# A change to a kernel

A Trainium2 kernel in Tile. Each change is traced through the code before it is run; then its result is given, and at the end why.

## The inputs

From the reference program:

~~~python
kernel_name = 'mk_gps_d1_gnn_r32_6e814c'
~~~

The reference program's inputs, by name, type and shape:

~~~text
x: float32 [3125, 256]
src: int32 [50000]
dst: int32 [50000]
L0_gnn_W: float32 [8, 256, 256]
L0_gnn_att_src: float32 [8, 256]
L0_gnn_att_dst: float32 [8, 256]
L0_gnn_bias_gat: float32 [8, 256]
L0_gnn_gate_weights: float32 [8]
L0_gnn_ln_gamma: float32 [256]
L0_gnn_ln_beta: float32 [256]
L0_gnn_Wo: float32 [256, 256]
L0_gnn_bo: float32 [256]
L0_mix_w_norm1: float32 [256]
L0_mix_w_qkv: float32 [256, 768]
L0_mix_w_out: float32 [256, 256]
L0_mix_b_out: float32 [256]
L0_mix_w_norm2: float32 [256]
L0_ffn_gate_w: float32 [256, 16]
L0_ffn_gate_b: float32 [16]
L0_ffn_w1: float32 [16, 256, 512]
L0_ffn_b1: float32 [16, 512]
L0_ffn_w2: float32 [16, 512, 256]
L0_ffn_b2: float32 [16, 256]
L0_ffn_gamma: float32 [256]
L0_ffn_beta: float32 [256]
~~~

## The kernel

This version passes the check below. Parts that the changes do not touch are left out, as marked.

~~~python
import math
from contextlib import ExitStack
import numpy as np
import concourse.bass as bass
import concourse.tile as tile
from concourse import mybir
from concourse._compat import with_exitstack
F32 = mybir.dt.float32
F16 = mybir.dt.float16
BF16 = mybir.dt.bfloat16
I32 = mybir.dt.int32
U16 = mybir.dt.uint16
AF = mybir.ActivationFunctionType
ALU = mybir.AluOpType
AX = mybir.AxisListType
PSUM = bass.MemoryType.PSUM
DRAM = bass.MemoryType.DRAM
N = 3125
D = 256
H = 8
E = 50000
P = 128
NT = 25
NPAD = NT * P
ROW = 528
F8 = mybir.dt.float8e4
ER, EC = 125, 400
SPAD = 32
SLEN = 51328
NX = 16
# ... lines 31 to 37 stand in the diff
def _windows(sig=4.0, head=256, c_head=8, c_tail=2):
    wins, a = [], 0
    while a < N:
        c, end = (c_head, head) if a < head else (c_tail, N)
        b = a + 1
        while b < end:
            m = E * (math.sqrt((b + 1) / N) - math.sqrt(a / N))
# ... lines 45 to 47 left out
        wins.append((a, b - a, c))
# ... lines 49 to 57 left out
class Plan:
    def __init__(self):
# ... lines 60 to 62 left out
        nodes = np.zeros((P, NT, 4), np.float32)
        p = np.arange(P)
        for t in range(NT):
            n = t * P + p
            nodes[:, t, 0] = np.where(n < N, n, 1e6)
        nodes[:, :, 2] = 1e6
        rows = np.zeros((NT, 3, 2, P), np.float32)
        rows[:, 1] = 1.0
        rows[:, 2, 1] = np.where(np.arange(NPAD).reshape(NT, P) < N, 0.0, 1e5)
        for (n0, nw, c) in wins:
            for j in range(nw):
                t, q = divmod(n0 + j, P)
                rows[t, 2, 1, q] = j
                nodes[q, t, 2] = c * P
# ... lines 77 to 81 left out
        self.rows = rows
        self.nodes = nodes
        self.jb, self.jb_at, self.jw = [], {}, []
# ... lines 85 to 102 left out
        self.jb = np.ascontiguousarray(np.stack(self.jb, 1))
# ... lines 104 to 150 left out
    return bass.AP(tensor=ap.tensor, offset=ap.offset, ap=[[0, n]] + [list(d) for d in ap.ap])
class Kern:
    def __init__(self, ctx, tc, A, out, dbg=None):
        self.ctx, self.tc, self.nc, self.A, self.out = ctx, tc, tc.nc, A, out
        self.uid = 0
    def pool(self, name, bufs=1, space=None, ctx=None, side=None):
        kw = {} if space is None else {"space": space}
        if side is not None:
            kw["side"] = side
        if space is not DRAM:
            kw["reuse_waits"] = "tile"
        return (ctx or self.ctx).enter_context(self.tc.tile_pool(name=name, bufs=bufs, **kw))
    def t(self, pool, shape, dt, tag, bufs=None):
        self.uid += 1
        kw = {} if bufs is None else {"bufs": bufs}
        return pool.tile(list(shape), dt, tag=tag, name=f"{tag}_{self.uid}", **kw)
    def iotaf(self, pool, shape, pattern, base, mult, tag):
        r = self.t(pool, shape, F32, tag)
        self.nc.gpsimd.iota(r, pattern=pattern, base=base, channel_multiplier=mult,
                            allow_small_or_imprecise_dtypes=True)
        return r
# ... lines 172 to 183 left out
    def split(self, hi, lo, src):
        nc = self.nc
        nc.scalar.activation(hi, src, AF.Copy)
        nc.vector.tensor_tensor(lo, src, hi, ALU.subtract)
    def three(self, ps, lh, rh, first=True, last=True):
# ... lines 189 to 195 left out
    def rows3(self, name, parts, scale):
        nc, sp = self.nc, self.sp
        n = sum(p[1] for p in parts)
        r = self.t(sp, [1, n], F32, "row_" + name)
        at = 0
        for ap, k, mem in parts:
            if mem:
                nc.sync.dma_start(r[:, at:at + k], ap[None, :])
            else:
                nc.vector.tensor_copy(r[:, at:at + k], ap)
            at += k
        if scale != 1.0:
            nc.vector.tensor_scalar(r, r, scale, None, ALU.mult)
        out = self.t(self.cp, [3, n], F16, "rows_" + name)
        for k in range(3):
            h = self.t(sp, [1, n], F16, f"row_{name}{k}")
            nc.vector.tensor_copy(h, r)
            if k < 2:
                nc.vector.tensor_tensor(r, r, h, ALU.subtract)
            nc.sync.dma_start(out[k:k + 1], h)
        return out
    def addrow(self, ps, m, row, start, stop, scaled=False):
        one = self.one64 if scaled else self.one3
        self.nc.tensor.matmul(ps, lhsT=one[:, :m], rhs=row, start=start, stop=stop)
    def consts(self):
        nc = self.nc
        cp = self.cp = self.pool("const")
        jp = self.t(cp, [P, P], I32, "jp")
        nc.gpsimd.iota(jp, pattern=[[1, P]], base=0, channel_multiplier=-1)
        self.id16 = self.t(cp, [P, P], F16, "id16")
        nc.vector.tensor_scalar(self.id16, jp, 0.0, None, ALU.is_equal)
        self.id32 = self.t(cp, [P, P], F32, "id32")
        nc.vector.tensor_scalar(self.id32, jp, 0.0, None, ALU.is_equal)
        self.iota = self.t(cp, [P, 1024], F16, "iota")
        nc.gpsimd.iota(self.iota, pattern=[[1, 1024]], base=0, channel_multiplier=0,
                       allow_small_or_imprecise_dtypes=True)
        self.ones32 = self.t(cp, [P, P], F32, "ones32")
        nc.vector.memset(self.ones32, 1.0)
        self.one3 = self.t(cp, [3, P], F16, "one3")
# ... lines 235 to 240 stand in the diff
        nc.sync.dma_start(self.tcol, self.A["c_tcol"])
        self.jw = self.t(cp, list(PLAN.jw.shape), F16, "jw")
        nc.sync.dma_start(self.jw, self.A["c_jw"])
    def gate(self):
        nc, A = self.nc, self.A
        sp = self.sp
# ... lines 247 to 249 left out
        nc.vector.tensor_reduce(m, g, AX.X, ALU.max)
        nc.vector.tensor_scalar(g, g, m, None, ALU.subtract)
        s = self.t(sp, [P, 1], F32, "gs")
        nc.scalar.activation(g, g, AF.Exp)
        nc.vector.tensor_reduce(s, g, AX.X, ALU.add)
        nc.vector.reciprocal(s, s)
        self.gw = self.t(self.cp, [P, H], F32, "gwn")
        nc.vector.tensor_scalar(self.gw, g, s, None, ALU.mult)
        lane = self.t(sp, [P, P // H, H], F32, "lanem")
        nc.vector.tensor_tensor(lane, self.gw[:, None, :].to_broadcast([P, P // H, H]),
                                self.id32.rearrange("p (a b) -> p a b", b=H), ALU.mult)
        self.glane = self.t(self.cp, [P, 1], F32, "glane")
        nc.vector.tensor_reduce(self.glane, lane.rearrange("p a b -> p (a b)"), AX.X, ALU.add)
        nc.vector.tensor_scalar(self.glane, self.glane, WS, None, ALU.mult)
# ... lines 264 to 266 left out
        nc.vector.tensor_scalar(gh, self.glane[:H], 1.0 / WS, None, ALU.mult)
        ps = self.t(self.psA, [P, 2 * D], F32, "psA")
        nc.tensor.matmul(ps[:1, :D], lhsT=gh, rhs=bg, start=True, stop=True)
        self.grow = self.rows3("gb", [(ps[:1, :D], D, False)], WS)
    def weights(self):
        nc, A = self.nc, self.A
        sp = self.sw
# ... lines 274 to 276 left out
        nc.vector.tensor_scalar(att, att, WS, None, ALU.mult)
        pt = self.t(self.psA, [P, 2 * D], F32, "psA")
        for b in range(2):
            nc.tensor.transpose(pt[:, b * 16:(b + 1) * 16], att[:, b * P:(b + 1) * P], self.id32[:16, :16])
# ... lines 281 to 309 left out
    def weights2(self):
        nc, A = self.nc, self.A
        sp, wp, cp = self.sp, self.wp, self.cp
        wn1 = self.t(sp, [P, 2], F32, "wn1")
        nc.sync.dma_start(wn1, A["L0_mix_w_norm1"].rearrange("(a p) -> p a", p=P))
        nc.vector.tensor_scalar(wn1, wn1, WS, None, ALU.mult)
        for a in range(2):
# ... lines 317 to 319 left out
            self.split(self.wq[:, 0, a], self.wq[:, 1, a], w)
        self.wout = self.t(wp, [P, 2, D], F32, "wout")
        nc.sync.dma_start(self.wout, A["L0_mix_w_out"].rearrange("(a p) d -> p a d", p=P))
        self.w2row = self.t(cp, [P, D], F32, "w2row")
        nc.sync.dma_start(self.w2row, bc(A["L0_mix_w_norm2"]))
        self.bm = self.t(cp, [P, P + 4], F32, "bm")
# ... lines 326 to 333 left out
        for a in range(2):
            ps = self.t(self.psA, [P, 2 * D], F32, "psA")
            for b in range(2):
                nc.tensor.transpose(ps[:, b * P:(b + 1) * P], wo[:, b, a * P:(a + 1) * P], self.id32)
            raw = self.t(sp, [P, D], F32, "woraw", bufs=2)
            nc.scalar.activation(raw, ps[:, :D], AF.Copy)
# ... lines 340 to 345 left out
        self.growb = self.rows3("g", [(A["L0_ffn_gate_b"], NX, True)], WS)
        gw = self.t(sp, [P, 2, NX], F32, "fgw")
        nc.sync.dma_start(gw, A["L0_ffn_gate_w"].rearrange("(a p) e -> p a e", p=P))
        nc.vector.tensor_scalar(gw, gw, WS, None, ALU.mult)
        self.fgw = self.t(wp, [P, 2, 2, NX], F16, "fgwhl")
        nc.vector.tensor_copy(self.fgw[:, 0], gw)
        nc.vector.tensor_tensor(self.fgw[:, 1], gw, self.fgw[:, 0], ALU.subtract)
        self.b2 = self.t(wp, [NX, D], F32, "b2")
        nc.sync.dma_start(self.b2, A["L0_ffn_b2"])
# ... lines 355 to 366 stand in the diff
        self.xn32 = self.t(dp, [NPAD, D], F32, "xn32")
# ... lines 368 to 376 stand in the diff
        sp = self.sp
        self.asd = self.t(self.cp, [P, NT, 2, 16], F16, "asd")
        self.r1 = self.t(self.cp, [P, 2, NT], F32, "r1")
        CH = 5
        x = self.t(sp, [P, NT, D], F32, "xall")
        rest = N - (NT - 1) * P
# ... lines 383 to 387 left out
        nc.sync.dma_start(x[:rest, NT - 1], A["x"][(NT - 1) * P:N])
# ... lines 389 to 400 left out
        for c0 in range(0, NT, CH):
            xn = x[:, c0:c0 + CH]
            for i in range(CH):
                t = c0 + i
                if i % 2:
                    nc.scalar.activation(xn[:, i], xn[:, i], AF.Identity, scale=rs[:, 0, t:t + 1], bias=nb[:, t:t + 1])
# ... lines 407 to 409 left out
            self.split(tr[:, :, 0:D], tr[:, :, D:2 * D], xn)
            xT = self.t(self.xp, [P, CH, 4, P], F16, "xT", bufs=3)
            for i in range(0, CH, 2):
                k = min(2, CH - i)
                pt = self.t(self.psZ, [P, 2, 4, P], F16, "psZ")
# ... lines 415 to 456 left out
        ps = self.t(self.psA, [P, 2 * D], F32, "psA")
# ... lines 458 to 462 left out
        nc.scalar.activation(q2, ps, AF.Relu, scale=r1p)
        nc.scalar.activation(e2, ps, AF.Relu, scale=r1n)
# ... lines 465 to 467 left out
        ps = self.t(self.psA, [P, 2 * D], F32, "psA")
# ... lines 469 to 474 left out
        ps = self.t(self.psA, [P, 2 * D], F32, "psA")
# ... lines 476 to 487 left out
        nc, A, sp = self.nc, self.A, self.sp
# ... lines 489 to 498 left out
    def edges(self):
        nc, A = self.nc, self.A
        sp, cp = self.sp, self.cp
# ... lines 502 to 526 left out
        for t in range(NT):
# ... lines 528 to 534 left out
            if t % 5 in (1, 3):
                nc.scalar.activation(junk, pr[:, :EC], AF.Sign, scale=-1.0, bias=nhalf[:, t:t + 1],
                                     accum_out=c2[:, t:t + 1])
                sgn = c2[:, t:t + 1]
                nc.vector.tensor_scalar(sgn, sgn, float(EC), 0.5, ALU.add, ALU.mult)
            else:
                nc.vector.tensor_scalar(junk, pr[:, :EC], nval[:, t:t + 1], 0.0, ALU.is_lt, ALU.add,
                                        accum_out=c2[:, t:t + 1])
# ... lines 543 to 545 left out
        ps = self.t(self.psS, [P, 2 * D], F32, "psS")
# ... lines 547 to 559 left out
        ps = self.t(self.psS, [P, 2 * D], F32, "psS")
# ... lines 561 to 573 left out
        nc, A, sp = self.nc, self.A, self.sp
# ... lines 575 to 581 left out
        nc, sp = self.nc, self.sp
# ... lines 583 to 591 left out
    def scan_rows(self, gi):
# ... lines 593 to 602 left out
        jb = self.t(hp, [P, nk, P], F16, "jb", bufs=2)
# ... lines 604 to 621 left out
    def merge_batch(self, b):
# ... lines 623 to 628 left out
        for gi, base in gs:
# ... lines 630 to 632 left out
            C = g[0][2]
# ... lines 634 to 641 left out
        ps = self.t(self.psS, [P, 2 * D], F32, "psS")
# ... lines 643 to 650 left out
        nc.gpsimd.indirect_dma_start(out=gi32[:nt], out_offset=None, in_=self.srcp,
                                     in_offset=bass.IndirectOffsetOnAxis(ap=bti[:nt], axis=1))
# ... lines 653 to 668 left out
        ps = self.t(self.psS, [P, 512], F32, "psS")
# ... lines 670 to 675 left out
        for gi, base in gs:
            self.tiles[gi] = (si, dl, base)
    def gather(self, gi):
        nc = self.nc
        g = PLAN.groups[gi]
        C, W = g[0][2], len(g)
        S = C * W
        si, dl, base = self.tiles[gi]
        asc = self.t(self.gp, [P, C, 2, W, H], F16, "asc", bufs=2)
        xg = []
        for s in range(S):
            if s % GC == 0:
                xg.append(self.t(self.gp, [P, GC, ROW], F16, "xg"))
            ins = nc.gpsimd.indirect_dma_start(
                out=xg[-1][:, s % GC], out_offset=None, in_=self.tab,
                in_offset=bass.IndirectOffsetOnAxis(ap=si[:, base + s:base + s + 1], axis=0))
            if s % GC == GC - 1 or s == S - 1:
                w0, wn = s // GC * GC // C, (s % GC + 1) // C
# ... lines 694 to 698 left out
    def group(self, gi, xg, asc):
# ... lines 700 to 702 left out
        C, W = g[0][2], len(g)
# ... lines 704 to 709 left out
        si, dl, base = self.tiles[gi]
# ... lines 711 to 719 left out
        fb = self.t(sc, [P, cap], F32, "fb")
# ... lines 721 to 736 left out
        neg = self.t(sc, [P, cap + 1], BF16, "neg")
# ... lines 738 to 761 left out
        for w, (n0, nw, _) in enumerate(g):
# ... lines 763 to 802 left out
        ps = self.t(self.psP, [P, D], F32, "psP")
        self.three(ps, [(zt[:, 0, a, h], zt[:, 1, a, h]) for a in range(2) for h in range(H)],
                   [(self.whl[:, a, h, 0], self.whl[:, a, h, 1]) for a in range(2) for h in range(H)], last=False)
        self.addrow(ps, P, self.grow, False, True, scaled=True)
# ... lines 807 to 818 left out
    def flush(self):
        if self.half:
            (self.held if self.tp is None else self.later).append((self.token(self.half, self.xx, self.rr), 13))
            self.half = []
    def beside(self, n=None):
        while (n is None or n > 0) and (self.later or self.active):
            while self.later and len(self.active) < 2:
                self.active.append(self.later.pop(0)[0])
            piece = self.active.pop(0)
            self.stages -= 1
            try:
                next(piece)
                self.active.append(piece)
# ... lines 832 to 835 left out
        if not self.later and not self.active:
            self.stages = 0
# ... lines 838 to 845 left out
    def normal(self, pool, out, x, mv, rs, k, tag):
# ... lines 847 to 849 left out
        for i in range(k):
            nc.scalar.activation(out[:, i], x[:, i], AF.Identity, scale=rs[:, i:i + 1], bias=nb[:, i:i + 1])
    def token(self, ts, xx, r):
        nc, tp = self.nc, self.tp
        k = len(ts)
        ms = [min(P, N - t * P) for t in ts]
        x = self.t(tp, [P, 2, D], F32, "kX", bufs=3)
        qT = self.t(tp, [P, 2, D], F32, "kA", bufs=3)
        for i, t in enumerate(ts):
            if ms[i] < P:
                nc.gpsimd.memset(x[:, i], 0.0)
# ... lines 861 to 867 stand in the diff
            ps = self.t(self.psA, [P, 2, D], F32, "psA")
            for a in range(2):
# ... lines 870 to 872 left out
            pss.append(ps)
        nc.vector.reciprocal(z[:, :k], z[:, :k])
        for i in range(k):
            nc.vector.tensor_tensor(at[:, i].rearrange("p (a h d) -> p a h d", a=2, h=4),
                                    pss[i][:, :, :P].rearrange("p a (h d) -> p a h d", h=4),
                                    z[:, i].unsqueeze(3).to_broadcast([P, 2, 4, 32]), ALU.mult)
        yield
        aT = self.turn32(at, k)
        yield
        ps = self.t(self.psA, [P, 2, D], F32, "psA")
# ... lines 883 to 894 left out
        for i in range(k):
            nc.scalar.activation(sq[:, i], h[:, i], AF.Square, accum_out=sm[:, i:i + 1])
# ... lines 897 to 909 left out
        ps = self.t(self.psA, [P, 2, D], F32, "psA")
# ... lines 911 to 915 left out
        for i, t in enumerate(ts):
            nc.sync.dma_start(self.out[t * P:t * P + ms[i]], h[:ms[i], i])
# ... lines 918 to 920 left out
        re = self.t(tp, [P, 2], F32, "k_re")
        nc.vector.tensor_scalar(ve[:, :k], mv[:, :k, 1], 1e-5, None, ALU.add)
# ... lines 923 to 937 stand in the diff
        ps = self.t(self.psA, [P, 2, D], F32, "psA")
        for i in range(k):
# ... lines 940 to 943 left out
        nc.scalar.activation(l[:, :k], ps[:, :k, :NX], AF.Copy, scale=1.0 / WS)
        m8 = self.t(tp, [P, 2, 8], F32, "k_m8")
        i8 = self.t(tp, [P, 2, 8], mybir.dt.uint32, "k_i8")
        for i in range(k):
            nc.vector.max(m8[:, i], l[:, i])
# ... lines 949 to 964 stand in the diff
        nc.vector.tensor_tensor(os_[:, :k], o2[:, :k, 0], o2[:, :k, 1], ALU.add)
        yield
        pc = self.t(self.psA, [P, 2, D], F32, "psA")
        rk = self.t(tp, [P, 2, NX], F32, "k_rk")
        for i in range(k):
            m = ms[i]
            nc.tensor.matmul(pc[:, i, :NX], lhsT=self.tri[:m, :P], rhs=os_[:m, i], start=True, stop=True)
            nc.tensor.matmul(pc[:, i, NX:2 * NX], lhsT=self.tri[:m, P:], rhs=os_[:m, i], start=True, stop=True)
        for i in range(k):
            nc.vector.tensor_tensor(rk[:, i], pc[:, i, :NX], self.carry, ALU.add)
# ... lines 975 to 996 stand in the diff
        for i in range(k):
            nc.tensor.transpose(pb[:NX, i, :P], rw[:, i], self.id32)
        wT = self.t(tp, [NX, 2, P], F32, "k_wT")
        nc.scalar.activation(wT[:, :k], pb[:NX, :k, :P], AF.Copy)
# ... lines 1001 to 1005 left out
        for i, t in enumerate(ts):
            nc.sync.dma_start(self.xb[t * P:(t + 1) * P], f[:, i])
    def turn32(self, src, k):
        nc = self.nc
        ps = self.t(self.psA, [P, 2, D], F32, "psA")
        for i in range(k):
            for a in range(2):
                nc.tensor.transpose(ps[:, i, a * P:(a + 1) * P], src[:, i, a * P:(a + 1) * P], self.id32)
        out = self.t(self.tp, [P, 2, 2, P], F32, "kC", bufs=3)
        nc.scalar.activation(out[:, :k].rearrange("p i a b -> p i (a b)"), ps[:, :k], AF.Copy)
# ... lines 1016 to 1100 stand in the diff
            w = self.t(wp, [P, 4 * D], F32, "wef")
            nc.sync.dma_start(w.rearrange("p (a f) -> p a f", a=a), A[name][e].rearrange("(a p) f -> p a f", p=P))
            h = self.t(wp, [P, 2, 4 * D], F16, "weh")
            nc.scalar.activation(h[:, 0], w, AF.Copy, scale=WS)
            nc.vector.scalar_tensor_tensor(h[:, 1], w, WS, h[:, 0], ALU.mult, ALU.subtract)
            nc.sync.dma_start(self.we[e].rearrange("p (k m f) -> p k m f", k=2, m=2)[:, :, k], h)
# ... lines 1107 to 1117 stand in the diff
        for j in range(4):
            nc.tensor.transpose(pt[:, j], xs[:, j * P:(j + 1) * P], self.id16)
        xT = self.t(ip, [P, 4, P], F16, "i_xT", bufs=2)
        nc.scalar.activation(xT, pt, AF.Copy)
        ph = self.t(self.psH, [P, 4, P], F32, "psH")
        for b in range(4):
            self.three(ph[:, b],
                       [(w[:, 0, a * FF + b * P:a * FF + (b + 1) * P], w[:, 1, a * FF + b * P:a * FF + (b + 1) * P])
                        for a in range(2)],
# ... lines 1127 to 1149 stand in the diff
        full = (r1 - r0) // P
        rest = r1 - r0 - full * P
        def rows(eng, src, tag, at=0):
            v = self.t(lp, [P, k, D], F32, tag)
            if rest:
                nc.gpsimd.memset(v[:, full], 0.0)
                eng.dma_start(v[:rest, full], src[at + r0 + full * P:at + r1])
# ... lines 1157 to 1166 stand in the diff
            nc.vector.bn_stats(st[:, i], xb[:, i])
            nc.vector.bn_aggr(mv[:, i], st[:, i])
        ve = self.t(lp, [P, k], F32, "l_ve")
        rs = self.t(lp, [P, k], F32, "l_rs")
        nb = self.t(lp, [P, k], F32, "l_nb")
# ... lines 1172 to 1178 stand in the diff
        nc.gpsimd.tensor_tensor(o, o, self.fbet[:, None, :].to_broadcast([P, k, D]), ALU.add)
        nc.gpsimd.dma_start(out=self.out[r0:r0 + full * P].rearrange("(c p) d -> p c d", p=P), in_=o[:, :full],
                            accum_op=ALU.add)
        if rest:
            nc.gpsimd.dma_start(out=self.out[r0 + full * P:r1], in_=o[:rest, full], accum_op=ALU.add)
    def ffn(self):
        nc = self.nc
        with ExitStack() as s:
            self.psX = self.pool("psX", bufs=2, space=PSUM, ctx=s)
# ... lines 1188 to 1200 stand in the diff
                if i:
                    self.item_out(i - 1, *last)
                last = cur
        with ExitStack() as s:
            self.lp = self.pool("last", bufs=2, ctx=s)
            self.fgam = self.t(self.lp, [P, D], F32, "fgam", bufs=1)
            self.fbet = self.t(self.lp, [P, D], F32, "fbet", bufs=1)
# ... lines 1208 to 1211 left out
    def gnn(self):
        batch_of = {gi: b for b, gs in enumerate(PLAN.batches) for gi, _ in gs}
        ng = len(PLAN.groups)
        nh = sum(g[0][2] > 2 for g in PLAN.groups)
# ... lines 1216 to 1222 stand in the diff
            self.psZ = self.pool("psZ", bufs=2, space=PSUM, ctx=s)
            ph = s.enter_context(ExitStack())
            self.psA = self.pool("psA", bufs=2, space=PSUM, ctx=ph)
            self.psK = self.pool("psK", space=PSUM, ctx=ph)
# ... lines 1227 to 1234 left out
            with ExitStack() as s2:
# ... lines 1236 to 1243 left out
                self.table()
                self.misfits()
# ... lines 1246 to 1252 stand in the diff
            self.mx = self.pool("mixp", bufs=2, ctx=right, side="right")
            head = s.enter_context(ExitStack())
            self.scp = self.pool("scoreh", ctx=head)
            merged, got, mixed, split = -1, {}, 0, 0
            for gi in range(ng + ahead):
# ... lines 1258 to 1265 left out
                if gi <= nh:
                    n = NT - len(mix)
                    self.later += mix[:-(-NT * (gi + 1) // (nh + 1)) - n]
                    del mix[:-(-NT * (gi + 1) // (nh + 1)) - n]
                    self.stages = 3 * len(self.later) + len(self.active)
                    if gi == 0:
                        self.beside()
                if gi > nh:
                    for _ in range(2):
                        if split < NX:
                            self.split_expert(split)
                            split += 1
                if gi >= ahead:
                    self.group(gi - ahead, *got.pop(gi - ahead))
                    if gi - ahead == nh - 1:
# ... lines 1281 to 1283 left out
                        ph.close()
                        self.psA = self.pool("psA", bufs=3, space=PSUM, ctx=ph)
                        self.scp = self.pool("score", ctx=s)
                        self.rq = self.pool("queue", bufs=2, ctx=right, side="right")
                        self.tp = self.pool("tok", bufs=2, ctx=right, side="right")
                        self.ep = self.pool("expert", ctx=right, side="right")
                        self.later += self.held
# ... lines 1291 to 1306 left out
    def general(self):
        nc, tc, A = self.nc, self.tc, self.A
        HALF, CK = NPAD // 2, 400
        agg = self.t(self.dp, [NPAD, D], F32, "agg")
        with ExitStack() as s:
            g1 = self.pool("gen1", ctx=s)
            g2 = self.pool("gen2", ctx=s)
            pc = self.pool("psC", space=PSUM, ctx=s)
            pw = self.pool("psW", bufs=2, space=PSUM, ctx=s)
            ei = self.t(g1, [ER, 2, EC], I32, "g_ei")
            nc.sync.dma_start(ei[:, 0], A["src"].rearrange("(p q) -> p q", q=EC))
            nc.sync.dma_start(ei[:, 1], A["dst"].rearrange("(p q) -> p q", q=EC))
            ef = self.t(g1, [ER, 2, EC], F32, "g_ef")
            nc.vector.tensor_copy(ef, ei)
            io = self.t(g1, [P, NPAD], F32, "g_io")
            nc.gpsimd.iota(io, pattern=[[1, NPAD]], base=0, channel_multiplier=0,
                           allow_small_or_imprecise_dtypes=True)
            own = self.t(g1, [P, NT], F32, "g_own")
            nc.gpsimd.iota(own, pattern=[[P, NT]], base=0, channel_multiplier=1,
                           allow_small_or_imprecise_dtypes=True)
            d0 = self.t(g1, [P, NT], F32, "g_d0")
            nc.gpsimd.iota(d0, pattern=[[P, NT]], base=0, channel_multiplier=0,
                           allow_small_or_imprecise_dtypes=True)
# ... lines 1330 to 1353 left out
            neg = self.t(g1, [P, NPAD], F32, "g_neg")
            col = self.t(g1, [P, 4], F32, "g_col")
            with tc.For_i(0, NT, 1) as d:
# ... lines 1357 to 1377 left out
                nc.vector.tensor_scalar(neg, cnt, 0.5, -BIGF, ALU.is_lt, ALU.mult)
                adc = self.t(g2, [P, 1, H], F32, "g_adc")
                nc.vector.tensor_copy(adc, ad[:, bass.ds(d, 1)])
                po = self.t(pc, [P, 512], F32, "psC0")
                for h in range(H):
                    for k in range(0, NPAD, 512):
                        n = min(512, NPAD - k)
# ... lines 1385 to 1388 left out
                    nc.vector.tensor_tensor(sc, sc, neg, ALU.add)
                    nc.vector.tensor_reduce(col[:, 0:1], sc, AX.X, ALU.max)
                    nc.vector.tensor_scalar(sc, sc, col[:, 0:1], None, ALU.subtract)
                    nc.scalar.activation(sc, sc, AF.Exp)
                    nc.vector.tensor_tensor(sc, sc, cnt, ALU.mult)
                    nc.vector.tensor_reduce(col[:, 1:2], sc, AX.X, ALU.add)
# ... lines 1395 to 1397 left out
                    for t in range(NT):
                        ps = self.t(pw, [P, 512], F32, "psW")
                        nc.tensor.transpose(ps[:, :P], sc[:, t * P:(t + 1) * P], self.id32)
                        aT = self.t(g2, [P, P], F32, "g_aT", bufs=2)
                        nc.scalar.activation(aT, ps[:, :P], AF.Copy)
                        nc.tensor.matmul(pz[:, :D], lhsT=aT, rhs=xn[:, t], start=(t == 0), stop=(t == NT - 1))
                    z = self.t(g2, [P, D], F32, "g_z")
                    nc.vector.tensor_copy(z, pz[:, :D])
                    for a in range(2):
                        ps = self.t(pw, [P, 512], F32, "psW")
                        nc.tensor.transpose(ps[:, :P], z[:, a * P:(a + 1) * P], self.id32)
                        zT = self.t(g2, [P, P], F32, "g_zT", bufs=2)
                        nc.scalar.activation(zT, ps[:, :P], AF.Copy)
                        nc.tensor.matmul(po[:, :D], lhsT=zT, rhs=W[:, a, h], start=(h == 0 and a == 0),
                                         stop=(h == H - 1 and a == 1))
                o = self.t(g2, [P, D], F32, "g_o")
                nc.vector.tensor_copy(o, po[:, :D])
                nc.sync.dma_start(agg.rearrange("(t p) d -> t p d", p=P)[bass.ds(d, 1)].rearrange("a p d -> (a p) d"), o)
        with ExitStack() as s:
# ... lines 1417 to 1427 stand in the diff
                ps = self.t(self.psA, [P, 2 * D], F32, "psA")
                self.addrow(ps[:, :D], P, self.grow, True, True, scaled=True)
                nc.vector.tensor_tensor(r, r, ps[:, :D], ALU.add)
                self.aggregated(t, r, 1.0 / (WS * WS))
# ... lines 1432 to 1435 left out
    def run(self):
        self.consts()
        self.dp = self.pool("dram", space=DRAM)
# ... lines 1439 to 1444 left out
_INS = ["x", "src", "dst", "L0_gnn_W", "L0_gnn_att_src", "L0_gnn_att_dst", "L0_gnn_bias_gat",
        "L0_gnn_gate_weights", "L0_gnn_ln_gamma", "L0_gnn_ln_beta", "L0_gnn_Wo", "L0_gnn_bo",
        "L0_mix_w_norm1", "L0_mix_w_qkv", "L0_mix_w_out", "L0_mix_b_out", "L0_mix_w_norm2",
        "L0_ffn_gate_w", "L0_ffn_gate_b", "L0_ffn_w1", "L0_ffn_b1", "L0_ffn_w2", "L0_ffn_b2",
# ... lines 1449 to 1452 left out
def kernel(**inputs):
# ... lines 1454 to 1456 left out
    arrays, A = {}, {}
    for name in _INS:
        arrays[name] = np.ascontiguousarray(np.asarray(inputs[name]))
    for name, a in CONSTS.items():
        arrays[name] = a
    for name, a in arrays.items():
        A[name] = nc.dram_tensor(name, a.shape, mybir.dt.from_np(a.dtype), kind="ExternalInput").ap()
    out = nc.dram_tensor("out", (N, D), F32, kind="ExternalOutput").ap()
# ... lines 1465 to 1468 left out
~~~

## The check

Each version is built for the chip and then run in the instruction-level simulator with its race detector on. The run must end, and the outputs must be finite and agree with the reference within bounds. A version can fail by a data race, a semaphore race, a deadlock, NaN or inf, wrong values, a read of memory that it has not written, or a refusal by the build. The simulator fills memory that was never written with NaN and refuses most reads of bytes that still belong to an earlier tile. Tile gives a tile its slot at its first write; tiles of one tag take their slots in the order in which the code first writes them, while other ready work may be reordered; a deadlock over slots is found when the kernel is built. The race detector takes semaphore waits and drains, with what follows from them, as order. Queue order serves between TensorE's matmuls and transposes, except in the row-tile case below; on another engine it does not order a compute instruction's write after an earlier compute instruction's read, whatever the distance. It also counts as data races, when nothing orders them, two engines on one PSUM bank and 32-partition quadrant, reads included; two matmuls from different row tiles of one tiling mode into one bank and quadrant; and two Pool instructions in which different Q7 cores both read or both write the same 16 partitions, the cores being counted from each operand's start partition. A wait on an engine's compute instruction covers its earlier compute instructions. Most reads of SBUF or PSUM bytes last written under another tensor's name are refused, padding included.

## Change 1, to the kernel above

~~~diff
--- before.py
+++ after.py
@@ -31,7 +31,9 @@
 FF = 512
 CAPX = NT * P
 NI = 64
-PTR = NX * CAPX + P
+TMID = 1562
+FROW = 2 * D + 6
+EROW = 16 * D + 8
 BIGF = 1e30
 WS = 64.0
 GC = 8
@@ -235,6 +237,9 @@
         nc.vector.memset(self.one3, 1.0)
         self.one64 = self.t(cp, [3, P], F16, "one64")
         nc.vector.memset(self.one64, WS)
+        self.pcol = self.iotaf(cp, [P, 3], [[0, 3]], 0, 1, "pcol")
+        nc.vector.tensor_scalar(self.pcol[:, 1:2], self.pcol[:, 0:1], float(NPAD), None, ALU.add)
+        nc.vector.tensor_scalar(self.pcol[:, 2:3], self.pcol[:, 1:2], -1.0, None, ALU.mult)
         self.nodes = self.t(cp, [P, NT, 4], F32, "nodes")
         nc.sync.dma_start(self.nodes, self.A["c_nodes"])
         self.tcol = self.t(cp, list(PLAN.tcol.shape), F32, "tcol")
@@ -355,12 +360,14 @@
         self.tri = self.t(cp, [P, 2 * P], F16, "tri")
         nc.sync.dma_start(self.tri, A["c_tri"])
         self.carry = self.t(cp, [P, NX], F32, "carry")
-        self.ebase = self.iotaf(cp, [P, NX], [[CAPX, NX]], 0, 0, "ebase")
-        nc.vector.tensor_copy(self.carry, self.ebase)
-        self.tokid = self.iotaf(cp, [P, NT, 2], [[P, NT], [CAPX, 2]], 0, 1, "tokid")
-        neg = self.t(sp, [P, 2 * PTR // P], F32, "ptneg")
-        nc.gpsimd.memset(neg, -1.0)
-        nc.sync.dma_start(self.pt.rearrange("a (p q) -> (a p) q", p=P), neg)
+        nc.vector.memset(self.carry, 0.0)
+        self.tokv = self.iotaf(cp, [P, NT], [[P, NT]], -TMID, 1, "tokv")
+        self.one = self.t(cp, [P, NT + 1, 2, NX], F16, "one")
+        self.rank = self.t(cp, [P, NT + 1, 2], F32, "rank")
+        self.order = []
+        z = self.t(sp, [P, D], F32, "xbz")
+        nc.gpsimd.memset(z, 0.0)
+        nc.sync.dma_start(self.xb[NPAD:], z)
     def tables(self):
         dp = self.dp
         self.tab = self.t(dp, [N, ROW], F16, "tab")
@@ -368,9 +375,8 @@
         self.xTd = self.t(dp, [NT, P, 4 * P], F16, "xTd")
         self.srcp = self.t(dp, [1, SLEN], I32, "srcp")
         self.qT = self.t(dp, [NT, P, D], F32, "qT")
-        self.xf = self.t(dp, [N, 2 * D], F16, "xf")
-        self.xb = self.t(dp, [NPAD, D], F32, "xb")
-        self.pt = self.t(dp, [1, 2 * PTR], F32, "pt")
+        self.xf = self.t(dp, [N, FROW], F16, "xf")
+        self.xb = self.t(dp, [NPAD + P, D], F32, "xb")
         self.we = self.t(dp, [NX, P, 16 * D], F16, "we")
     def table(self):
         nc, A = self.nc, self.A
@@ -861,7 +867,7 @@
             nc.sync.dma_start(x[:ms[i], i], self.A["x"][t * P:t * P + ms[i]])
             nc.sync.dma_start(qT[:, i], self.qT[t])
         yield
-        at = self.t(tp, [P, 2, D], F32, "kB", bufs=3)
+        at = self.t(tp, [P, 2, D], F32, "kB", bufs=2)
         z = self.t(tp, [P, 2, 2, 4], F32, "k_z")
         pss = []
         for i in range(k):
@@ -923,15 +929,13 @@
         self.rsqrt(tp, re[:, :k], ve[:, :k])
         f = self.t(tp, [P, 2, D], F32, "kX", bufs=3)
         self.normal(tp, f, h, mv, re, k, "k_b")
-        fr = self.t(tp, [P, 2, 2, D], F16, "kB", bufs=3)
-        self.split(fr[:, :k, 0], fr[:, :k, 1], f[:, :k])
-        for i, t in enumerate(ts):
-            nc.sync.dma_start(self.xf[t * P:t * P + ms[i]], fr[:ms[i], i].rearrange("p a d -> p (a d)"))
+        fr = self.t(tp, [P, 2, FROW], F16, "kF", bufs=2)
+        self.split(fr[:, :k, :D], fr[:, :k, D:2 * D], f[:, :k])
         yield
         pt = self.t(self.psA, [P, 8, P], F16, "psA")
         for i in range(k):
             for j in range(4):
-                nc.tensor.transpose(pt[:, 4 * i + j], fr[:, i, j // 2, (j % 2) * P:(j % 2 + 1) * P], self.id16)
+                nc.tensor.transpose(pt[:, 4 * i + j], fr[:, i, j * P:(j + 1) * P], self.id16)
         fT = self.t(tp, [P, 8, P], F16, "kC", bufs=3)
         nc.scalar.activation(fT[:, :4 * k], pt[:, :4 * k], AF.Copy)
         yield
@@ -949,16 +953,22 @@
             nc.vector.max_index(i8[:, i], m8[:, i], l[:, i])
         i2 = self.t(tp, [P, 2, 2], F32, "k_i2")
         nc.vector.tensor_copy(i2[:, :k], i8[:, :k, :2])
-        g2 = self.t(tp, [P, 2, 2, 2], F32, "k_g2")
-        w0, w1 = g2[:, :k, 0, 1], g2[:, :k, 1, 1]
+        g2 = self.t(tp, [P, 2, 2], F32, "k_g2")
+        w0, w1 = g2[:, :k, 0], g2[:, :k, 1]
         nc.vector.tensor_tensor(w1, m8[:, :k, 1], m8[:, :k, 0], ALU.subtract)
         nc.scalar.activation(w1, w1, AF.Exp)
         nc.vector.tensor_scalar(w0, w1, 1.0, None, ALU.add)
         nc.vector.reciprocal(w0, w0)
         nc.vector.tensor_tensor(w1, w1, w0, ALU.mult)
+        gx = fr[:, :, 2 * D:2 * D + 6].bitcast(F32)
+        nc.vector.tensor_copy(gx[:, :k, 0], i2[:, :k, 0])
+        nc.vector.tensor_scalar(gx[:, :k, 2], w1, 1.0 / (WS * WS), None, ALU.mult)
+        nc.vector.scalar_tensor_tensor(gx[:, :k, 1], w0, 1.0 / (WS * WS), gx[:, :k, 2], ALU.mult, ALU.subtract)
         for i, t in enumerate(ts):
-            nc.scalar.activation(g2[:, i, :, 0], self.tokid[:, t], AF.Copy)
-        o2 = self.t(tp, [P, 2, 2, NX], F16, "k_o2")
+            nc.sync.dma_start(self.xf[t * P:t * P + ms[i], :2 * D + 6], fr[:ms[i], i, :2 * D + 6])
+        at = len(self.order)
+        self.order += ts
+        o2 = self.one[:, at:at + 2]
         nc.vector.tensor_tensor(o2[:, :k], self.iota[:, None, None, :NX].to_broadcast([P, k, 2, NX]),
                                 i2[:, :k].unsqueeze(3).to_broadcast([P, k, 2, NX]), ALU.is_equal)
         os_ = self.t(tp, [P, 2, NX], F16, "k_os")
@@ -975,22 +985,9 @@
             nc.vector.tensor_tensor(self.carry, self.carry, pc[:, i, NX:2 * NX], ALU.add)
         jk = self.t(tp, [P, 2, 2, NX], F32, "k_jk")
         nc.vector.tensor_tensor(jk[:, :k], o2[:, :k], rk[:, :k, None, :].to_broadcast([P, k, 2, NX]), ALU.mult)
-        po = self.t(tp, [P, 2, 2], F32, "k_po")
-        nc.vector.tensor_reduce(po[:, :k], jk[:, :k], AX.X, ALU.add)
-        pi = self.t(tp, [P, 2, 2], I32, "k_pi")
-        nc.vector.tensor_copy(pi[:, :k], po[:, :k])
-        for i in range(k):
-            m = ms[i]
-            for c in range(2):
-                s = nc.gpsimd.indirect_dma_start(
-                    out=self.pt.rearrange("a (r k) -> (a r) k", k=2),
-                    out_offset=bass.IndirectOffsetOnAxis(ap=pi[:m, i, c:c + 1], axis=0),
-                    in_=g2[:m, i, c], in_offset=None)
-                for o in self.ptput:
-                    self.tc.declare_no_dep(s.ins, o.ins, reason="every choice has a row of its own")
-                self.ptput.append(s)
+        nc.vector.tensor_reduce(self.rank[:, at:at + k], jk[:, :k], AX.X, ALU.add)
         yield
-        nc.vector.tensor_tensor(jk[:, :k], o2[:, :k], g2[:, :k, :, 1:2].to_broadcast([P, k, 2, NX]), ALU.mult)
+        nc.vector.tensor_tensor(jk[:, :k], o2[:, :k], g2[:, :k].unsqueeze(3).to_broadcast([P, k, 2, NX]), ALU.mult)
         rw = self.t(tp, [P, 2, NX], F32, "k_rw")
         nc.vector.tensor_tensor(rw[:, :k], jk[:, :k, 0], jk[:, :k, 1], ALU.add)
         pb = self.t(self.psA, [P, 2, D], F32, "psA")
@@ -1016,85 +1013,72 @@
         return out
     def ffn_plan(self):
         nc, fp = self.nc, self.fp
+        ip, row0, neg0 = (self.pcol[:, k:k + 1] for k in range(3))
+        i16 = self.iota[:, :NX]
         ci = self.t(fp, [P, NX], I32, "f_ci")
-        nc.vector.tensor_tensor(ci, self.carry, self.ebase, ALU.subtract)
-        nc.vector.tensor_scalar(ci, ci, float(P - 1), None, ALU.add)
+        nc.vector.tensor_scalar(ci, self.carry, float(P - 1), None, ALU.add)
         nc.vector.tensor_scalar(ci, ci, 7, None, ALU.logical_shift_right)
         n = self.t(fp, [P, NX], F32, "f_n")
-        nc.vector.tensor_copy(n, ci)
-        on = self.t(fp, [P, NX], F32, "f_on")
-        nc.vector.memset(on, 1.0)
+        nc.vector.tensor_scalar(n, ci, 1.0, None, ALU.max)
         cum = self.t(fp, [P, NX], F32, "f_cum")
-        nc.vector.tensor_tensor_scan(cum, on, n, 0.0, ALU.mult, ALU.add)
-        def places(item, k, tag):
-            le = self.t(fp, [P, k, NX], F32, tag + "le")
-            nc.vector.tensor_tensor(le, cum[:, None, :].to_broadcast([P, k, NX]),
-                                    item.unsqueeze(2).to_broadcast([P, k, NX]), ALU.is_le)
-            e = self.t(fp, [P, k], F32, tag + "e")
-            nc.vector.tensor_reduce(e, le, AX.X, ALU.add)
-            nc.vector.tensor_tensor(le, le, n[:, None, :].to_broadcast([P, k, NX]), ALU.mult)
-            b = self.t(fp, [P, k], F32, tag + "b")
-            nc.vector.tensor_reduce(b, le, AX.X, ALU.add)
-            nc.vector.tensor_tensor(b, item, b, ALU.subtract)
-            live = self.t(fp, [P, k], F32, tag + "l")
-            nc.vector.tensor_scalar(live, e, float(NX) - 0.5, None, ALU.is_lt)
-            nc.vector.tensor_tensor(b, b, live, ALU.mult)
-            return e, b
-        it = self.t(fp, [P, NI], F32, "f_it")
-        nc.gpsimd.iota(it, pattern=[[1, NI]], base=0, channel_multiplier=0, allow_small_or_imprecise_dtypes=True)
-        ip = self.t(fp, [P, 1], F32, "f_ip")
-        nc.gpsimd.iota(ip, pattern=[[0, 1]], base=0, channel_multiplier=1, allow_small_or_imprecise_dtypes=True)
-        e, _ = places(it, NI, "fa")
-        nc.vector.tensor_scalar(e, e, float(NX - 1), None, ALU.min)
+        nc.vector.tensor_tensor_scan(cum, self.ones32[:, :NX], n, 0.0, ALU.mult, ALU.add)
+        base = self.t(fp, [P, NX], F32, "f_base")
+        nc.vector.tensor_tensor(base, cum, n, ALU.subtract)
+        no = len(self.order)
+        jb = self.t(fp, [P, 2 * no, NX], F32, "f_jb")
+        nc.vector.tensor_tensor(jb, self.one[:, :no].rearrange("p t c e -> p (t c) e"),
+                                base[:, None, :].to_broadcast([P, 2 * no, NX]), ALU.mult)
+        it = self.t(fp, [P, 2 * no], F32, "f_it")
+        nc.vector.tensor_reduce(it, jb, AX.X, ALU.add)
+        rank = self.rank[:, :no].rearrange("p t c -> p (t c)")
+        ri = self.t(fp, [P, 3, 2 * no], I32, "f_ri")
+        nc.vector.tensor_copy(ri[:, 0], rank)
+        nc.vector.tensor_scalar(ri[:, 1], ri[:, 0], 7, None, ALU.logical_shift_right)
+        nc.vector.tensor_scalar(ri[:, 2], ri[:, 0], P - 1, None, ALU.bitwise_and)
+        rf = self.t(fp, [P, 2, 2 * no], F32, "f_rf")
+        nc.vector.tensor_copy(rf, ri[:, 1:])
+        nc.vector.tensor_tensor(it, it, rf[:, 0], ALU.add)
+        lt = self.order.index(NT - 1)
+        dead = self.t(fp, [P, 1], F32, "f_dead")
+        nc.vector.tensor_scalar(dead, self.nodes[:, NT - 1, 0:1], 1e5, 1e4, ALU.is_gt, ALU.mult)
+        nc.vector.tensor_scalar(it[:, 2 * lt:2 * lt + 2], it[:, 2 * lt:2 * lt + 2], dead, None, ALU.add)
+        pt = self.t(self.psY, [P, D], F32, "psY")
+        for x in range(2 * no):
+            lw = self.t(fp, [P, P], F16, "f_lw", bufs=4)
+            nc.vector.tensor_scalar(lw, self.iota[:, :P], rf[:, 1, x:x + 1], None, ALU.is_equal)
+            v = self.t(fp, [P, NI], F16, "f_v", bufs=4)
+            t = self.order[x // 2]
+            nc.vector.tensor_scalar(v, self.iota[:, :NI], it[:, x:x + 1], self.tokv[:, t:t + 1], ALU.is_equal, ALU.mult)
+            nc.tensor.matmul(pt[:, :NI], lhsT=lw, rhs=v, start=(x == 0), stop=(x == 2 * no - 1))
+        q = self.t(fp, [P, NX], F32, "f_q")
+        nc.vector.scalar_tensor_tensor(q, base, float(P), self.carry, ALU.mult, ALU.add)
+        ge = self.t(fp, [NI, NX], F32, "f_ge")
+        el = self.t(fp, [NI, 2], F32, "f_el")
+        nc.vector.tensor_scalar(ge, base[:NI], ip[:NI], 0.0, ALU.is_le, ALU.add, accum_out=el[:, 0:1])
+        nc.vector.tensor_scalar(el[:, 0:1], el[:, 0:1], -1.0, None, ALU.add)
+        nc.vector.scalar_tensor_tensor(ge, i16[:NI], el[:, 0:1], q[:NI], ALU.is_equal, ALU.mult)
+        nc.vector.tensor_reduce(el[:, 1:2], ge, AX.X, ALU.add)
+        nc.vector.scalar_tensor_tensor(el[:, 1:2], ip[:NI], -float(P), el[:, 1:2], ALU.mult, ALU.add)
+        dg = self.t(fp, [NI, 2, NI], F32, "f_dg")
+        for k in range(2):
+            nc.vector.tensor_scalar(dg[:, k], self.id32[:NI, :NI], el[:, k:k + 1], None, ALU.mult)
+        pe = self.t(self.psY, [P, D], F32, "psY")
+        nc.tensor.matmul(pe[:, :2 * NI], lhsT=self.ones32[:NI], rhs=dg.rearrange("p k i -> p (k i)"),
+                         start=True, stop=True)
+        self.ef = self.t(fp, [P, NI], F32, "f_ef")
+        nc.vector.tensor_copy(self.ef, pe[:, :NI])
         self.ei = self.t(fp, [P, NI], I32, "f_ei")
-        nc.vector.tensor_copy(self.ei, e)
-        ep, bp = places(ip, 1, "fb")
-        nc.vector.tensor_scalar(ep, ep, float(2 * CAPX), None, ALU.mult)
-        nc.vector.scalar_tensor_tensor(bp, bp, float(2 * P), ep, ALU.mult, ALU.add)
-        bi = self.t(fp, [P, 1], I32, "f_bi")
-        nc.vector.tensor_copy(bi, bp)
-        pg = self.t(fp, [NI, P, 2], F32, "f_pg")
-        nc.gpsimd.indirect_dma_start(out=pg.rearrange("p a b -> p (a b)"), out_offset=None, in_=self.pt,
-                                     in_offset=bass.IndirectOffsetOnAxis(ap=bi[:NI], axis=1))
-        pk = self.t(fp, [NI, 2, P], F32, "f_pk")
-        nc.vector.tensor_copy(pk, pg.rearrange("p a b -> p b a"))
-        ps = self.t(self.psY, [P, D], F32, "psY")
-        for k in range(2):
-            nc.tensor.transpose(ps[:, k * NI:(k + 1) * NI], pk[:, k], self.id32[:NI, :NI])
-        ids = self.t(fp, [P, NI], F32, "f_ids")
-        nc.vector.tensor_copy(ids, ps[:, :NI])
-        self.gwt = self.t(fp, [P, NI], F32, "f_gwt")
-        nc.vector.tensor_scalar(self.gwt, ps[:, NI:2 * NI], 1.0 / (WS * WS), None, ALU.mult)
-        ok = self.t(fp, [P, NI], F32, "f_ok")
-        nc.vector.tensor_scalar(ok, ids, 0.0, None, ALU.is_ge)
-        du = self.t(fp, [P, NI], F32, "f_du")
-        nc.gpsimd.iota(du, pattern=[[P, NI]], base=2 * CAPX, channel_multiplier=1,
-                       allow_small_or_imprecise_dtypes=True)
+        nc.vector.tensor_copy(self.ei, self.ef)
+        live = self.t(fp, [P, NI], F32, "f_live")
+        nc.vector.tensor_scalar(live, pe[:, NI:2 * NI], ip, None, ALU.is_gt)
         row = self.t(fp, [P, NI], F32, "f_row")
-        nc.vector.tensor_tensor(row, ids, du, ALU.subtract)
-        nc.vector.tensor_tensor(row, row, ok, ALU.mult)
-        nc.vector.tensor_tensor(row, row, du, ALU.add)
+        nc.vector.tensor_scalar(row, live, neg0, row0, ALU.mult, ALU.add)
+        tok = self.t(fp, [P, NI], F32, "f_tok")
+        nc.vector.scalar_tensor_tensor(tok, pt[:, :NI], float(TMID), live, ALU.add, ALU.mult)
+        self.toki = self.t(fp, [P, NI], I32, "f_toki")
+        nc.vector.tensor_copy(self.toki, tok)
         self.rowi = self.t(fp, [P, NI], I32, "f_rowi")
-        nc.vector.tensor_copy(self.rowi, row)
-        nc.vector.tensor_scalar(ok, ids, float(CAPX), None, ALU.is_ge)
-        nc.vector.scalar_tensor_tensor(ids, ok, -float(CAPX), ids, ALU.mult, ALU.add)
-        nc.vector.tensor_scalar(ids, ids, 0.0, None, ALU.max)
-        self.toki = self.t(fp, [P, NI], I32, "f_toki")
-        nc.vector.tensor_copy(self.toki, ids)
-        self.y = self.t(self.dp, [2 * CAPX + NI * P, D], F32, "y")
-        self.b1 = self.t(fp, [P, NX, 4], F32, "f_b1")
-        nc.sync.dma_start(self.b1, self.A["L0_ffn_b1"].rearrange("e (b p) -> p e b", p=P))
-        nc.vector.tensor_scalar(self.b1, self.b1, WS, None, ALU.mult)
-        ohe = self.t(fp, [P, NI, NX], F32, "f_ohe")
-        iox = self.t(fp, [P, NX], F32, "f_iox")
-        nc.gpsimd.iota(iox, pattern=[[1, NX]], base=0, channel_multiplier=0, allow_small_or_imprecise_dtypes=True)
-        nc.vector.tensor_tensor(ohe, iox[:, None, :].to_broadcast([P, NI, NX]),
-                                e.unsqueeze(2).to_broadcast([P, NI, NX]), ALU.is_equal)
-        self.b1i = self.t(fp, [P, NI, 4], F32, "f_b1i")
-        tmp = self.t(fp, [P, NI, NX], F32, "f_tmp")
-        for b in range(4):
-            nc.vector.tensor_tensor(tmp, ohe, self.b1[:, None, :, b].to_broadcast([P, NI, NX]), ALU.mult)
-            nc.vector.tensor_reduce(self.b1i[:, :, b], tmp, AX.X, ALU.add)
+        nc.vector.tensor_tensor(self.rowi, row, tok, ALU.add)
     def split_expert(self, e):
         nc, A, wp = self.nc, self.A, self.ep
         for k, (name, a) in enumerate((("L0_ffn_w1", 2), ("L0_ffn_w2", 4))):
@@ -1107,11 +1091,13 @@
     def item_in(self, i):
         nc, ip = self.nc, self.ip
         with self.tc.issue_after(self.wget[i - 3].ins) if i > 2 else ExitStack():
-            e = nc.vector.value_load(self.ei[0:1, i:i + 1], min_val=0, max_val=NX - 1)
-        w = self.t(ip, [P, 2, 8 * D], F16, "i_w", bufs=3)
+            e = nc.vector.value_load(self.ei[0:1, i:i + 1], min_val=0, max_val=min(i, NX - 1))
+        wb = self.t(ip, [P, EROW], F16, "i_w", bufs=3)
         self.wget.append(nc.vector.tensor_copy(
-            w.rearrange("p k f -> p (k f)"), self.wres[:, bass.ds(e, 1)].rearrange("p a f -> p (a f)")))
-        xs = self.t(ip, [P, 2 * D], F16, "i_xs", bufs=4)
+            wb, self.wres[:, :min(i + 1, NX)][:, bass.ds(e, 1)].rearrange("p a f -> p (a f)")))
+        w = wb[:, :16 * D].rearrange("p (k f) -> p k f", k=2)
+        b1 = wb[:, 16 * D:].bitcast(F32)
+        xs = self.t(ip, [P, FROW], F16, "i_xs", bufs=5)
         nc.gpsimd.indirect_dma_start(out=xs, out_offset=None, in_=self.xf,
                                      in_offset=bass.IndirectOffsetOnAxis(ap=self.toki[:, i:i + 1], axis=0))
         pt = self.t(self.psX, [P, 4, P], F16, "psX")
@@ -1127,23 +1113,24 @@
                        [(xT[:, a], xT[:, 2 + a]) for a in range(2)])
         hf = self.t(ip, [P, 4, P], F32, "i_hf", bufs=2)
         for b in range(4):
-            nc.scalar.activation(hf[:, b], ph[:, b], AF.Relu, bias=self.b1i[:, i, b:b + 1])
+            nc.scalar.activation(hf[:, b], ph[:, b], AF.Relu, bias=b1[:, b:b + 1])
         hh = self.t(ip, [P, 2, 4, P], F16, "i_hh", bufs=2)
         self.split(hh[:, 0], hh[:, 1], hf)
-        return w, hh
-    def item_out(self, i, w, hh):
+        return w, hh, xs
+    def item_out(self, i, w, hh, xs):
         nc, ip = self.nc, self.ip
         py = self.t(self.psY, [P, D], F32, "psY")
         self.three(py, [(hh[:, 0, b], hh[:, 1, b]) for b in range(4)],
                    [(w[:, 0, 2 * FF + b * D:2 * FF + (b + 1) * D], w[:, 1, 2 * FF + b * D:2 * FF + (b + 1) * D])
                     for b in range(4)])
+        gx = xs[:, 2 * D:].bitcast(F32)
+        g = self.t(ip, [P, 1], F32, "i_g", bufs=3)
+        nc.vector.tensor_scalar(g, gx[:, 0:1], self.ef[:, i:i + 1], gx[:, 1:2], ALU.is_equal, ALU.mult)
+        nc.vector.tensor_tensor(g, g, gx[:, 2:3], ALU.add)
         ys = self.t(ip, [P, D], F32, "i_ys", bufs=3)
-        nc.vector.tensor_scalar(ys, py, self.gwt[:, i:i + 1], None, ALU.mult)
-        s = nc.gpsimd.indirect_dma_start(out=self.y, out_offset=bass.IndirectOffsetOnAxis(
-            ap=self.rowi[:, i:i + 1], axis=0), in_=ys, in_offset=None)
-        for o in self.yput:
-            self.tc.declare_no_dep(s.ins, o.ins, reason="rows of different items are different rows")
-        self.yput.append(s)
+        nc.vector.tensor_scalar(ys, py, g, None, ALU.mult)
+        nc.gpsimd.indirect_dma_start(out=self.xb, out_offset=bass.IndirectOffsetOnAxis(
+            ap=self.rowi[:, i:i + 1], axis=0), in_=ys, in_offset=None, compute_op=ALU.add)
     def final(self, c0, k):
         nc, lp = self.nc, self.lp
         r0, r1 = c0 * P, min(N, (c0 + k) * P)
@@ -1157,10 +1144,6 @@
             eng.dma_start(v[:, :full], src[at + r0:at + r0 + full * P].rearrange("(c p) d -> p c d", p=P))
             return v
         xb = rows(nc.sync, self.xb, "l_xb")
-        y0 = rows(nc.scalar, self.y, "l_y0")
-        y1 = rows(nc.sync, self.y, "l_y1", CAPX)
-        nc.vector.tensor_tensor(xb, xb, y0, ALU.add)
-        nc.vector.tensor_tensor(xb, xb, y1, ALU.add)
         st = self.t(lp, [P, k, 6], F32, "l_st")
         mv = self.t(lp, [P, k, 2], F32, "l_mv")
         for i in range(k):
@@ -1172,7 +1155,7 @@
         nc.vector.tensor_scalar(ve, mv[:, :, 1], 1e-5, None, ALU.add)
         self.rsqrt(lp, rs, ve)
         nc.vector.scalar_tensor_tensor(nb, mv[:, :, 0], -1.0, rs, ALU.mult, ALU.mult)
-        o = self.t(lp, [P, k, D], F32, "l_y0")
+        o = self.t(lp, [P, k, D], F32, "l_o")
         for i in range(k):
             nc.scalar.activation(o[:, i], xb[:, i], AF.Identity, scale=rs[:, i:i + 1], bias=nb[:, i:i + 1])
         nc.vector.tensor_tensor(o, o, self.fgam[:, None, :].to_broadcast([P, k, D]), ALU.mult)
@@ -1188,13 +1171,16 @@
             self.psH = self.pool("psH", bufs=3, space=PSUM, ctx=s)
             self.psY = self.pool("psY", bufs=3, space=PSUM, ctx=s)
             wr = self.pool("wres", ctx=s)
-            self.wres = self.t(wr, [P, NX, 16 * D], F16, "wres")
+            self.wres = self.t(wr, [P, NX, EROW], F16, "wres")
             for e in range(NX):
-                (nc.scalar if e % 2 else nc.sync).dma_start(self.wres[:, e], self.we[e])
+                nc.gpsimd.dma_start(self.wres[:, e, :16 * D], self.we[e])
             self.fp = self.pool("fplan", ctx=s)
             self.ip = self.pool("item", ctx=s)
+            b1 = self.t(self.fp, [P, NX, 4], F32, "f_b1")
+            nc.sync.dma_start(b1, self.A["L0_ffn_b1"].rearrange("e (b p) -> p e b", p=P))
+            nc.vector.tensor_scalar(self.wres[:, :, 16 * D:].bitcast(F32), b1, WS, None, ALU.mult)
             self.ffn_plan()
-            self.yput, self.wget = [], []
+            self.wget = []
             last = None
             for i in range(NI + 1):
                 cur = self.item_in(i) if i < NI else None
@@ -1216,7 +1202,7 @@
         ahead = 1
         self.rows, self.tiles, self.zt, self.zn = {}, {}, {}, {}
         self.half, self.later, self.active, self.stages = [], [], [], 0
-        self.ptput, self.v, self.held, self.tp = [], {}, [], None
+        self.v, self.held, self.tp = {}, [], None
         with ExitStack() as s:
             self.psP = self.pool("psP", space=PSUM, ctx=s)
             self.psS = self.pool("psS", bufs=2, space=PSUM, ctx=s)
@@ -1246,7 +1232,7 @@
                 self.sp = self.pool("startx", ctx=s2, side="right")
                 self.gate()
                 self.weights2()
-            self.gp = self.pool("xg", bufs=8, ctx=s)
+            self.gp = self.pool("xg", bufs=7, ctx=s)
             self.pp = self.pool("pm", bufs=2, ctx=s)
             self.zp = self.pool("zt", bufs=2, ctx=s)
             self.rq = self.pool("queueh", bufs=1, ctx=s)
@@ -1417,11 +1403,8 @@
             self.psA = self.pool("psA", bufs=4, space=PSUM, ctx=s)
             self.rq = self.pool("queue2", bufs=2, ctx=s)
             self.tp = self.pool("tok2", ctx=s)
-            nc.vector.tensor_copy(self.carry, self.ebase)
-            neg = self.t(self.tp, [P, 2 * PTR // P], F32, "ptneg")
-            nc.vector.memset(neg, -1.0)
-            nc.sync.dma_start(self.pt.rearrange("a (p q) -> (a p) q", p=P), neg)
-            self.half, self.later, self.active, self.stages, self.ptput = [], [], [], 0, []
+            nc.vector.memset(self.carry, 0.0)
+            self.half, self.later, self.active, self.stages, self.order = [], [], [], 0, []
             for t in range(NT):
                 r = self.t(self.tp, [P, D], F32, "g_agg")
                 nc.sync.dma_start(r, agg[t * P:(t + 1) * P])
~~~

### Trace

1. The diff in order.
 - Constants: PTR goes; TMID 1562, FROW 518, EROW 4104 come.
 - Consts: `pcol` [P,3].
 - weights2: `carry` zeroed, `tokv`, `one` [P,26,2,16] F16, `rank` [P,26,2], zeros into `xb[NPAD:]`.
 - DRAM: xf rows become 518 wide, xb gets 128 more rows, pt goes.
 - token: tag kB falls to 2 slots, tag kF holds `fr` plus three fp32 words, the pt scatters go.
 - ffn_plan: rewritten around 50 one-hot matmuls in psY.
 - Items: weight row carries b1, `xs` carries the gate, scatter adds into xb.
 - final: reads xb only. ffn: wres loads move to gpsimd. gnn: xg falls from 8 to 7 slots. general: resets `order` and `carry`.

2. `pcol` is p in three columns, then column 1 is p+3200 and column 2 is -(p+3200). `row` is live*neg0+row0: 0 when live, p+3200 when not. `tok` is multiplied by live, so `rowi` is the token or 3200..3327. xb has 3328 rows. Rows 3200 upward are zeroed by `xbz` before the add, and rows 0..3199 come from f. In bounds and written under the same name.

3. Do the three fp32 words fit in F16 rows? `fr[:, :, 512:518].bitcast(F32)` starts at byte 1024, or 1036+1024=2060 for i=1, both multiples of 4, and gives 3 words. All three are written before the xf DMA: word 0 from i2, word 2 from w1, word 1 as w0-w1 scaled. At item_out, (word0==e)*word1+word2 gives w0 or w1 over WS². Both choices come out right. The transposes read columns j*128, hi for j=0,1 and lo for 2,3, as in the old indexing.

4. Is `at` reused dangerously? `turn32(at,k)` is issued before `at = len(self.order)`, and both names are generator locals. `at` and `order` change without a yield between. The final `at` is at most 24, so `one[:, 24:26]` fits 26. With k=1 only `:k` is written. Rank and carry pair up in issue order on VectorE, with the dependencies generated by the framework.

5. `order` is build-time state, and general() resets it. ffn_plan uses whichever trace came last. General appends tiles 0..24. In gnn, at most two generators rotate FIFO, so tokens of equal length reach the append in starting order; mix pieces do not overtake one token with another. Windows ascend in n0 as `_windows` builds them, but whether gnn also takes the tiles as 0..24 is not shown. The aggregation calls and `run` are left out, so the equality is not proved.

6. Run the plan. n=max(ceil(c/128),1), base is the exclusive sum. The item total is at most (6250+16*127)/128=64.7, so 64; a zero-count expert costs 1 in place of 0, no worse than one token. All fit NI. An item i has at least one item per preceding expert, so e<=i: item 0 gives 0, item 63 gives at most 15. The new `max_val=min(i, NX-1)` and the slice `:min(i+1,NX)` hold.

7. `it` is base[e]+rank>>7, the lane is rank&127. For x=0, x=24 and x=49, lw selects the lane and v holds (iota==it)*tokv. tokv spans -1562..1637, exact in F16. Each (lane,item) receives one term, so the fp32 sum is exact; adding 1562 gives the token. The last tile has 53 real rows. `dead` adds 1e4 to `it` for the other 75, whose nodes entry is 1e6, so v is 0 there. Their `one` and `rank` come from zeroed x and are finite. Carry counts only `:m`.

8. Live counts: q=128*base+carry, and el[:,1]=q[e]-128*i. For a surplus item e=15 and the result is <=0, so nothing is live. A zero-count expert gives 0. The ones matmul over 64 diagonal rows broadcasts both columns; each sum has one nonzero term. `ef` and `ei` are whole numbers.

9. PSUM: pt and pe are two of three psY slots, 2+3+3=8 banks for psX, psH, psY. Only pt accumulates over several matmuls, with start on x=0 alone, and pe has its own bank, so no zero region is cleared under it. Each VectorE instruction takes one PSUM input. Readers wait on the matmuls through the generated waits.

10. The scatter add: could read-modify-writes collide? The Trainium skill says an accumulate may lose another write to the same bytes, and that indices must be unique within one DMA. Within an item a token occurs once per expert, and dummy rows are p+3200, all different. Across items the `declare_no_dep` calls are removed, so overlapping xb writes are ordered by semaphore. The issuer is GpSimd, which accumulation requires. final reads xb after them. That closes both halves.

11. b1 inside the weight row: wres[:, :, 4096:] as F32 is [P,16,4] at byte 8192 of an 8208-byte row, aligned, written by VectorE. The gpsimd DMAs write :4096, so every copied byte has a writer. The copy to `wb` is an F16 tensor_copy over fp32 bits. Could that spoil them? The high half is a non-finite F16 pattern only for huge biases. The low half may be a NaN pattern; a quieted payload would move the fp32 value by about 2^-14 relative, within tolerance. F16 subnormals survive fp32. Whether a finite check looks at such a view is not shown; the same remark holds for the xf DMA. This stays a residual risk.

12. Slots. kF: two active generators hold one `fr` each, and a third starts only after one ends, so 2 suffice. kB: `at` lives until turn32, one per generator; other users of the tag may be hidden. xg with 7 slots: a prefetch of the next group may wait for the current group's reads, and those do not need the prefetch. i_xs is read in item_out one item later, and 5 slots cover that.

13. Space: per partition, wres grows 256 bytes, i_w 48, i_xs about 1.1 KiB. The plan loses `f_ohe`, `f_tmp` and the [64,16] places tiles, over 12 KiB, and gains `f_jb` at 3200 bytes and small tiles. In gnn, xg drops 8448 bytes against about 2 KiB in each of the token and const pools. No growth threatens the limit.

14. Forecast: no certain fault is found. The riskiest new access is the accumulating scatter into xb, closed by the removal of `declare_no_dep` together with the distinct dummy rows of `pcol`. What remains uncertain is the F16 copy of fp32 bits and the tile order of the two paths.

Verdict before the run: it passes the check (chance of passing: 75 in 100).

### Result

The version produced NaN or inf.

~~~text
NonfiniteError: kF_863_5687 has 5 nan elements, 0.007541023166023166%
~~~

## Trying a fix

Step 11 left this as a residual risk and named the xf DMA. Tag `kF` is `fr`; 5 NaN at 0.00754% means 66304 elements, 128 rows of 518 F16, so the DMA into `self.xf` reads low halves of the fp32 words in `gx`. The b1 words behind `wb` share the slip. Both need finite F16 halves.

~~~diff
--- before.py
+++ after.py
@@ -961,8 +961,9 @@
         nc.vector.reciprocal(w0, w0)
         nc.vector.tensor_tensor(w1, w1, w0, ALU.mult)
-        gx = fr[:, :, 2 * D:2 * D + 6].bitcast(F32)
+        gx = self.t(tp, [P, 2, 3], F32, "k_gx")
         nc.vector.tensor_copy(gx[:, :k, 0], i2[:, :k, 0])
-        nc.vector.tensor_scalar(gx[:, :k, 2], w1, 1.0 / (WS * WS), None, ALU.mult)
-        nc.vector.scalar_tensor_tensor(gx[:, :k, 1], w0, 1.0 / (WS * WS), gx[:, :k, 2], ALU.mult, ALU.subtract)
+        nc.vector.tensor_copy(gx[:, :k, 2], w1)
+        nc.vector.tensor_tensor(gx[:, :k, 1], w0, w1, ALU.subtract)
+        self.split(fr[:, :k, 2 * D:2 * D + 3], fr[:, :k, 2 * D + 3:2 * D + 6], gx[:, :k])
         for i, t in enumerate(ts):
             nc.sync.dma_start(self.xf[t * P:t * P + ms[i], :2 * D + 6], fr[:ms[i], i, :2 * D + 6])
@@ -1097,5 +1098,6 @@
             wb, self.wres[:, :min(i + 1, NX)][:, bass.ds(e, 1)].rearrange("p a f -> p (a f)")))
         w = wb[:, :16 * D].rearrange("p (k f) -> p k f", k=2)
-        b1 = wb[:, 16 * D:].bitcast(F32)
+        b1 = self.t(ip, [P, 4], F32, "i_b1", bufs=2)
+        nc.vector.tensor_tensor(b1, wb[:, 16 * D:16 * D + 4], wb[:, 16 * D + 4:16 * D + 8], ALU.add)
         xs = self.t(ip, [P, FROW], F16, "i_xs", bufs=5)
         nc.gpsimd.indirect_dma_start(out=xs, out_offset=None, in_=self.xf,
@@ -1124,10 +1126,11 @@
                    [(w[:, 0, 2 * FF + b * D:2 * FF + (b + 1) * D], w[:, 1, 2 * FF + b * D:2 * FF + (b + 1) * D])
                     for b in range(4)])
-        gx = xs[:, 2 * D:].bitcast(F32)
+        gx = self.t(ip, [P, 3], F32, "i_gx", bufs=3)
+        nc.vector.tensor_tensor(gx, xs[:, 2 * D:2 * D + 3], xs[:, 2 * D + 3:2 * D + 6], ALU.add)
         g = self.t(ip, [P, 1], F32, "i_g", bufs=3)
         nc.vector.tensor_scalar(g, gx[:, 0:1], self.ef[:, i:i + 1], gx[:, 1:2], ALU.is_equal, ALU.mult)
         nc.vector.tensor_tensor(g, g, gx[:, 2:3], ALU.add)
         ys = self.t(ip, [P, D], F32, "i_ys", bufs=3)
-        nc.vector.tensor_scalar(ys, py, g, None, ALU.mult)
+        nc.vector.tensor_scalar(ys, py, g, 1.0 / (WS * WS), ALU.mult, ALU.mult)
         nc.gpsimd.indirect_dma_start(out=self.xb, out_offset=bass.IndirectOffsetOnAxis(
             ap=self.rowi[:, i:i + 1], axis=0), in_=ys, in_offset=None, compute_op=ALU.add)
@@ -1179,5 +1182,6 @@
             b1 = self.t(self.fp, [P, NX, 4], F32, "f_b1")
             nc.sync.dma_start(b1, self.A["L0_ffn_b1"].rearrange("e (b p) -> p e b", p=P))
-            nc.vector.tensor_scalar(self.wres[:, :, 16 * D:].bitcast(F32), b1, WS, None, ALU.mult)
+            nc.vector.tensor_scalar(b1, b1, WS, None, ALU.mult)
+            self.split(self.wres[:, :, 16 * D:16 * D + 4], self.wres[:, :, 16 * D + 4:16 * D + 8], b1)
             self.ffn_plan()
             self.wget = []
~~~

Three values in high and low halves fill the same 6 columns, and four biases the same 8, so both row widths stay. Every F16 view then holds numbers. The expert index stays exact; gates, kept unscaled until `ys`, lose about 2^-24 at most. Added space is under 200 bytes per partition, and each new tile is read within its own item. The larger risk is a second fault in the accumulating scatter or the dynamic slice, which this run may not have reached. Chance of passing: 70 in 100.

The patched version passed the check.

The run confirms that finite F16 halves satisfy the check; it was not run on a chip. The patch cures the fault for the check without taking the change back. No run tested the b1 hunks alone. "Both need finite F16 halves" is too strong: F32 views of the same bytes should also serve. The split gives up some precision and fp32's range: a b1 whose 64-fold exceeds F16 now overflows. It adds VectorE and ScalarE work.

## Why change 1 failed

The deciding rule is the check's: a version fails by NaN or inf, and the message's count of F16 elements shows that the values are judged under the operand's dtype. Before the change, `xf` rows held only the F16 parts of `f`, and the gate weights travelled in F32 tiles. The expert id has zero low bits, but the low half of a gate word is nearly arbitrary. A plain same-dtype DMA moves bytes, so the reported read would harm no chip (not run).

On a chip. Only the checker objects to this; by the code and the pages no harm to the result on a chip follows (not run).

The trace in hindsight. Step 11 reached the mechanism and dropped it: "Whether a finite check looks at such a view is not shown; the same remark holds for the xf DMA. This stays a residual risk." The check's own text lists NaN as a failure, and the odds were never counted. For `b1` they depend on unprinted values. For the `xf` DMA they do not. Of 65,536 F16 patterns 2,046 are NaN, so the 256 low halves of two gate words in 128 rows give about 8 per full tile. With 24 full tiles a clean run is practically impossible. Step 3 tested alignment, writers and the gate arithmetic, not what the F16 `dma_start` would see. Step 14 called the matter merely uncertain and ranked the accumulating scatter as the riskiest access.

The patched version keeps the scatter, the `order` logic and two `kF` slots, so those closures agree with its result.

To carry over. When a change packs fp32 words into an F16 tile through `bitcast`, check every later read that covers them under the F16 dtype, and count how often either half has all its F16 exponent bits set. Storing each value as a high and a low F16 part avoids this as long as the value fits F16's range and the lost precision is acceptable.
